# A change to a kernel

A Trainium2 kernel in raw Bass. Each change is traced through the code before it is run; then its result is given, and at the end why.

## The inputs

From the reference program:

~~~python
kernel_name = 'mk_metaformer_d4_conv_nchw256_r4_2789e0'
~~~

The reference program's inputs, by name, type and shape:

~~~text
x: float32 [4, 64, 16, 16]
L0_conv_W: float32 [64, 64]
L0_conv_b: float32 [64]
L0_ffn_Wr: float32 [64, 8]
L0_ffn_br: float32 [8]
L0_ffn_W1: float32 [8, 64, 128]
L0_ffn_b1: float32 [8, 128]
L0_ffn_W2: float32 [8, 128, 64]
L0_ffn_b2: float32 [8, 64]
L0_ffn_gamma: float32 [64]
L0_ffn_beta: float32 [64]
L1_conv_w1: float32 [64, 64, 1, 1]
L1_conv_b1: float32 [64]
L1_conv_w3: float32 [64, 64, 3, 3]
L1_conv_b3: float32 [64]
L1_conv_w5: float32 [64, 64, 5, 5]
L1_conv_b5: float32 [64]
L1_conv_wq: float32 [32, 64, 1, 1]
L1_conv_bq: float32 [32]
L1_conv_wk: float32 [32, 64, 1, 1]
L1_conv_bk: float32 [32]
L1_conv_wv: float32 [64, 64, 1, 1]
L1_conv_bv: float32 [64]
L1_conv_sigma: float32 []
L1_conv_ca_w1: float32 [4, 64, 1, 1]
L1_conv_ca_w2: float32 [64, 4, 1, 1]
L1_conv_sa_w: float32 [1, 2, 7, 7]
L1_conv_tail_w: float32 [64, 128, 1, 1]
L1_conv_tail_b: float32 [64]
L1_ffn_Wg: float32 [64, 8]
L1_ffn_bg: float32 [8]
L1_ffn_W1: float32 [8, 64, 256]
L1_ffn_b1: float32 [8, 256]
L1_ffn_W2: float32 [8, 256, 64]
L1_ffn_b2: float32 [8, 64]
L2_conv_conv_w: float32 [64, 256]
L2_conv_gamma: float32 [64]
L2_conv_beta: float32 [64]
L2_ffn_gate_w: float32 [64, 8]
L2_ffn_gate_b: float32 [8]
L2_ffn_W1: float32 [8, 64, 128]
L2_ffn_b1: float32 [8, 128]
L2_ffn_W2: float32 [8, 128, 64]
L2_ffn_b2: float32 [8, 64]
L3_conv_Wk: float32 [64, 64]
L3_conv_bk: float32 [64]
L3_conv_Wq: float32 [64, 64]
L3_conv_bq: float32 [64]
L3_conv_Wv: float32 [64, 64]
L3_conv_bv: float32 [64]
L3_conv_Wr: float32 [64, 64]
L3_conv_br: float32 [64]
L3_conv_w_dw: float32 [64, 2]
L3_ffn_gate_w: float32 [64, 8]
L3_ffn_gate_b: float32 [8]
L3_ffn_W1: float32 [8, 64, 128]
L3_ffn_b1: float32 [8, 128]
L3_ffn_W2: float32 [8, 128, 64]
L3_ffn_b2: float32 [8, 64]
~~~

## The kernel

This version passes the check below. Parts that the changes do not touch are left out, as marked.

~~~python
import math
import numpy as np
import concourse.bass as bass
from concourse import mybir
from contextlib import ExitStack
BATCH, CH, SIDE = 4, 64, 16
PIX = SIDE * SIDE
HALVES, INNER = 2, BATCH // 2
PART = HALVES * CH
COLS = INNER * PIX
TILES = COLS // 128
EXPERTS, TOP_K = 8, 2
HIDDEN = [128, 256, 128, 128]
# ... lines 14 to 33 left out
        at, spans[pack] = 0, {}
# ... lines 35 to 39 left out
def metaformer(nc, a):
    F32, F16, BF16 = mybir.dt.float32, mybir.dt.float16, mybir.dt.bfloat16
    ALU, ACT, AX = mybir.AluOpType, mybir.ActivationFunctionType, mybir.AxisListType.X
    mm, tr = nc.tensor.matmul, nc.tensor.transpose
    act = nc.scalar.activation
    V, G = nc.vector, nc.gpsimd
    SPANS, WIDTHS = pack_plan()
    with ExitStack() as ctx:
        def sb(name, shape, dt=F32):
            return ctx.enter_context(nc.sbuf_tensor(name, shape, dt))
        def sem(name):
            return ctx.enter_context(nc.semaphore(name))
        both = [ctx.enter_context(nc.psum_tensor(f"banks{2 * i}{2 * i + 1}", [128, 1024], F32)) for i in range(2)]
        bank = [both[i // 2][:, (i % 2) * 512:(i % 2 + 1) * 512] for i in range(4)]
# ... lines 54 to 74 left out
        normed = 3 * [sb(f"normed{k}", [PART, COLS]) for k in range(3)]
        x = [x_in] + (3 * [sb(f"x{k}", [PART, COLS]) for k in range(3)])[:8]
        split_x = [sb(f"split_x{h}", [128, COLS], F16) for h in range(HALVES)]
        padded = [sb(f"padded{h}", [128, INNER * PAD_SIDE * PAD_SIDE], F16) for h in range(HALVES)]
# ... lines 79 to 84 left out
        def P(p, name):
            o, w = SPANS[p][name]
            return pack[p][:, o:o + w]
        def chunk(t, j):
            return t[:, j * PIX:(j + 1) * PIX]
        def tile(t, i):
            return t[:, i * 128:(i + 1) * 128]
        names = """act_chain ao_ps att_exp att_in att_ps attn bn_ab bn_out bn_ps bn_rstd bn_stats bn_var
            borders_zero c_tok ca_cl ca_e ca_h ca_in ca_r ca_s cbam_done conv_done conv_loaded conv_out
            conv_split ctx_ps ctx_sb dist dve_chain e_key e_lev field_bias final_ps first_loaded gated_c
            gauss_loaded haar idle_work_zero k_ps l0_exp l0_exp_in l0_loaded l0_mixed l0_part l0_q l0_relu
# ... lines 96 to 107 stand in the diff
        def _(sp):
            sp.dma_start(x_in[:, :], a["x"]).then_inc(S["x_loaded"], 16)
            sp.dma_start(pack["l0"][:, :], a["pack_l0"]).then_inc(S["l0_loaded"], 16)
            sp.dma_start(stage[0][:, :], a["w1_0"]).then_inc(S["w1_loaded0"], 16)
            sp.dma_start(w2[0][:, :], a["w2_0"]).then_inc(S["w2_loaded0"], 16)
            sp.dma_start(conv5[:, :], a["conv5"]).then_inc(S["conv_loaded"], 16)
            sp.dma_start(conv3[:, :], a["conv3"]).then_inc(S["conv_loaded"], 16)
            sp.dma_start(conv1[:, :], a["conv1"]).then_inc(S["conv_loaded"], 16)
            sp.dma_start(stage[1][:, :], a["w1_1"]).then_inc(S["w1_loaded1"], 16)
            sp.dma_start(w2[1][:, :], a["w2_1"]).then_inc(S["w2_loaded1"], 16)
            sp.dma_start(toeplitz[:, :], a["toeplitz"]).then_inc(S["toeplitz_loaded"], 16)
# ... lines 119 to 123 left out
            sp.dma_start(pack["l3"][:, :], a["pack_l3"]).then_inc(S["l3_loaded"], 16)
            for j in range(INNER):
                sp.wait_ge(S["x_ready"], 2 * 8 + j + 1 - 2)
# ... lines 127 to 132 left out
        ekey, query, qtok = mixer[0], mixer[1], mixer[2:6]
        usum = sb("usum", [128, INNER])
        usum_wide = sb("usum_wide", [128, INNER * 128])
        l0 = {n: sb(f"l0_{n}", [128, 32]) for n in "logit shifted prob scaled shifted2 prob2 shifted3 exp3 picked".split()}
        l0_small = {n: sb(f"l0s_{n}", [128, 8]) for n in "peak sum inv load scale peak2 sum2 inv2 peak3 sum3 inv3".split()}
# ... lines 138 to 153 left out
        v_rows = sb("v_rows", [128, 8 * 65])
# ... lines 155 to 164 left out
        hpad = sb("hpad", [128, 2 * 10 * 16])
        bn = sb("bn", [128, 24])
        fbias = sb("fbias", [128, 8])
        peak = sb("peak", [128, 8])
        Z = sb("Z", [128, 8])
        iZ = sb("iZ", [128, 8])
        spare = [buf[:, i * COLS:(i + 1) * COLS] for buf in hidden for i in range(2)]
        elev, lap = spare[0:3], spare[3:5]
        spare = [buf[:, i * COLS:(i + 1) * COLS] for buf in (relu_sim, sq_sim) for i in range(4)]
        y_sb = spare
        tok = dict(zip("v l1 l2 ek e0 e1 e2 value".split(), spare))
# ... lines 176 to 184 stand in the diff
        NE = EXPERTS
        def grid(ap):
            return ap.rearrange("p (y x) -> p y x", x=SIDE)
        pads = [padded[h][:, :].rearrange("p (b y x) -> p b y x", b=INNER, y=PAD_SIDE) for h in range(2)]
        def spread_to(ap, n):
            g = ap.shape[1]
            return ap.unsqueeze(2).broadcast_to([ap.shape[0], g, n])
        def repeat(ap, n):
            return ap.unsqueeze(1).broadcast_to([ap.shape[0], n, ap.shape[1]])
        def g8(ap):
            return ap.rearrange("p (g e) -> p g e", e=8)
        class Steps:
            def __init__(self, eng, name):
                self.eng, self.sem, self.n = eng, S[name], 0
            def mark(self, ins):
                ins.then_inc(self.sem, 1)
                self.n += 1
                return self.n
            def link(self, ins):
                self.mark(ins)
                self.eng.wait_ge(self.sem, self.n)
# ... lines 206 to 215 left out
        def _(pe):
            def busy(n, out):
                cols = out.shape[-1]
                for _ in range(n):
                    mm(out, idle_work[:, 0:128], idle_work[:, 0:cols], start=True, stop=True)
# ... lines 221 to 230 left out
            def x_ready(k):
                return lambda j: pe.wait_ge(S["x_ready"], x_count(k, j))
            def experts(l, k):
                fc, base = fc_of[l], unit_base[l]
                if l:
                    pe.wait_ge(S["ln_out"], 2 * k + 2)
# ... lines 237 to 240 left out
                    last.then_inc(S["route_logits"], 1)
# ... lines 242 to 247 left out
                def wide(e):
                    if e == 0:
                        pe.wait_ge(S["route_rows"], l)
# ... lines 251 to 268 left out
                for u in range(units):
# ... lines 270 to 272 left out
                    at = e * HIDDEN[l] + f * 128
                    for h in range(HALVES):
                        out = both[u % 2][:, h * 512:(h + 1) * 512]
                        if u == 0:
                            pe.wait_ge(S["split_lo"], 4 * l + 2 * h + 2)
                            pe.wait_ge(S["split_hi"], 4 * l + 2 * h + 2)
# ... lines 279 to 300 left out
                last = mm(tile(bank[4], i), tile(normed[0], i), P("l0", "W"), start=True, stop=True)
            last.then_inc(S["l0_t"], 1)
            busy(4, bank[0][:, :])
            for j in range(INNER):
                pe.wait_ge(S["l0_xn"], j + 1)
                for h in range(HALVES):
                    for m in range(2):
                        at = j * PIX + m * 128
# ... lines 309 to 312 left out
            for j in range(INNER):
                pe.wait_ge(S["l0_simsq"], 2 * j + 2)
                for m in range(2):
                    for h in range(HALVES):
                        at = (2 * j + m) * 128 + 64 * h
# ... lines 318 to 349 left out
            last.then_inc(S["qk_done"], 1)
            pe.wait_ge(S["ca_in"], 1)
            mm(bank[3][0:8, 0:4], P("l1", "ca1"), stats[:, :], start=True, stop=True).then_inc(S["ca_h"], 1)
            for i in range(TILES):
                last = mm(tile(bank[2], i), tile(O, i), P("l1", "wv"), start=True, stop=True)
            last.then_inc(S["v_rows_ps"], 1)
            pe.wait_ge(S["small_loaded"], 64)
            pe.wait_ge(S["ca_r"], 1)
            mm(bank[3][:, 0:2], ca2[0:8, :], ca_in[:, :], start=True, stop=True).then_inc(S["ca_s"], 1)
            def distances(j):
                for h in range(HALVES):
                    for m in range(2):
                        at = j * PIX + m * 128
# ... lines 363 to 366 left out
            pe.wait_ge(S["qk_lin"], 4)
            pe.wait_ge(S["qk_sq"], 4)
            pe.wait_ge(S["pool_setup"], SETUP)
# ... lines 370 to 372 left out
                last = tr(tile(bank[3], i % 2 * 2 + i // 2), tile(gated, i), P("l0", "identity"))
            last.then_inc(S["c_tok"], 1)
            distances(1)
            pe.wait_ge(S["toeplitz_loaded"], 16)
            pe.wait_ge(S["v_rows"], 1)
            pe.wait_ge(S["sa_in"], 2)
            feats = sa_feat[:, :].rearrange("p (c b n h) -> p c n b h", c=2, b=INNER, n=2)
            for c in range(2):
                for n in range(2):
                    at = 8 * c + 4 * n
                    last = mm(bank[2][0:4, 0:PIX], sa_feat[:, at:at + 4], toeplitz[:, (2 * c + n) * PIX:(2 * c + n + 1) * PIX],
                              start=c + n == 0, stop=c + n == 2)
            last.then_inc(S["sa_ps"], 1)
            pe.wait_ge(S["qk_sb"], 1)
            for j in range(INNER):
                pe.wait_ge(S["attn"], 2 * j + 2)
                for r in range(4):
                    for m in range(2):
                        for h in range(HALVES):
                            i = 2 * j + h
                            at = i * 512 + m * PIX + r
# ... lines 394 to 398 left out
                if j == 0:
                    busy(6, bank[3][:, :])
                    pe.wait_ge(S["sa_map"], 1)
# ... lines 402 to 404 left out
                    last.then_inc(S["sa_bc"], 1)
            pe.wait_ge(S["cbam_done"], 1)
            for j in range(INNER):
                mm(bank[2 + j][:, 0:PIX], P("l1", "tail0"), chunk(cbam, j), start=True, stop=False)
                pe.wait_ge(S["nonlocal_in"], j + 1)
                mm(bank[2 + j][:, 0:PIX], P("l1", "tail1"), chunk(nonlocal_, j), start=False, stop=True)\
                    .then_inc(S["tail"], 1)
            norm(4, x[3], x_ready(3))
            experts(1, 4)
            norm(5, x[4], x_ready(4))
            pe.wait_ge(S["l2_loaded"], 16)
            pe.wait_ge(S["ln_out"], 12)
            mm(bank[0][:, :], P("l2", "w0"), normed[5][:, :], start=True, stop=True).then_inc(S["w0_ps"], 1)
            pe.wait_ge(S["haar"], 3)
            for i in range(3):
                last = mm(bank[1][:, 0:128], P("l2", f"w{i + 1}"), detail[:, i * 128:(i + 1) * 128],
                          start=i == 0, stop=i == 2)
            last.then_inc(S["z_ps"], 1)
            busy(18, bank[3][:, :])
            pe.wait_ge(S["bn_stats"], 1)
            mm(bank[2][:, 0:2], P("l2", "pair_mean"), bn[:, 6:8], start=True, stop=True).then_inc(S["bn_ps"], 1)
            busy(14, bank[3][:, :])
            norm(6, x[5], x_ready(5))
            experts(2, 6)
            norm(7, x[6], x_ready(6))
            U = normed[7]
            pe.wait_ge(S["l3_loaded"], 16)
            pe.wait_ge(S["gauss_loaded"], 16)
            pe.wait_ge(S["ln_out"], 16)
            for i in range(TILES):
# ... lines 435 to 443 stand in the diff
                    last = mm(bank[4 + j][:, :], tile(tok["v"], 2 * j + n), gauss[:, n * 512:(n + 1) * 512],
# ... lines 445 to 494 stand in the diff
                mm(bank[1 + j][:, 0:PIX], mix_bd[:, j * 128:(j + 1) * 128], chunk(query, j), start=True, stop=True)\
                    .then_inc(S["final_ps"], 1)
            norm(8, x[7], x_ready(7))
            experts(3, 8)
        @block.scalar
        def _(sc):
            sc.dma_start(pack["first"][:, :], a["pack_first"]).then_inc(S["first_loaded"], 16)
            nc.scalar.preload_act_table_set("natural_log_exp_and_others")
            st = Steps(sc, "act_chain")
            def norm(k):
                eps = P("first", "eps6" if LN_EPS[k] == 1e-6 else "eps5")
                for j in range(INNER):
                    sc.wait_ge(S["ln_centered"], 2 * k + j + 1)
                    act(chunk(squares, j), bank[4 + j][:, 0:PIX], ACT.Square).then_inc(S["ln_squared"], 1)
                for j in range(INNER):
                    sc.wait_ge(S["ln_variance"], 2 * k + j + 1)
                    st.link(act(chunk(log_var, j), bank[6 + j][:, 0:PIX], ACT.Ln, bias=eps))
                    act(chunk(rstd, j), chunk(log_var, j), ACT.Exp, scale=-0.5).then_inc(S["ln_rstd"], 1)
            def split(k, l):
                for h in range(HALVES):
                    for j in range(INNER):
                        if h == 0:
                            sc.wait_ge(S["ln_out"], 2 * k + j + 1)
                        act(chunk(split_x[h], j)[64 * h:64 * h + 64, :], chunk(normed[k], j)[64 * h:64 * h + 64, :],
                            ACT.Copy).then_inc(S["split_hi"], 1)
                nc.scalar.preload_act_table_set("gelu_and_others")
            def tanh_half(out, in_):
                return act(out, in_, ACT.Tanh, scale=0.5)
            def experts(l, between):
                fc, base = fc_of[l], unit_base[l]
                between(-1)
                for u in range(NE * fc):
                    e, f = divmod(u, fc)
                    sc.wait_ge(S["moe_hidden"], base + u + 1)
                    if u >= 3:
                        sc.wait_ge(S["moe_y"], base + u - 2)
                    act(hidden[u % 3][:, :], both[u % 2][:, :], ACT.Gelu,
                        bias=P(f"l{l}", "e_b1")[:, e * fc + f:e * fc + f + 1]).then_inc(S["moe_gelu"], 1)
                    between(u)
                    if u and u % fc == 0:
                        e = u // fc - 1
                        sc.wait_ge(S["moe_y"], base + u)
                        act(y_sb[e], bank[4 + e % 2][:, :], ACT.Identity, bias=P(f"l{l}", "e_b2")[:, e:e + 1])\
                            .then_inc(S["moe_y_sb"], 1)
                if l:
                    sc.wait_ge(S["moe_wide"], NE * l)
                    act(last_wide[:, :], bank[7][:, :], ACT.Copy).then_inc(S["last_wide"], 1)
                nc.scalar.preload_act_table_set("natural_log_exp_and_others")
            def route_exp(l):
                def step(u):
                    if u < 0:
                        sc.wait_ge(S["route_shift"], l)
                        tanh_half(rt["exp"][:, :], rt["shifted"][:, :]).then_inc(S["route_exp"], 1)
                return step
            sc.wait_ge(S["first_loaded"], 16)
            norm(0)
            for j in range(INNER):
                act(chunk(rs2, j), chunk(log_var, j), ACT.Exp, scale=-1.0).then_inc(S["l0_rs2"], 1)
            for j in range(INNER):
                sc.wait_ge(S["l0_q"], j + 1)
                st.link(act(chunk(lognorm, j), chunk(qnorm, j), ACT.Ln, scale=float(CH)))
                act(chunk(rnorm, j), chunk(lognorm, j), ACT.Exp, scale=-0.5).then_inc(S["l0_rn"], 1)
            for i in range(BATCH):
                sc.wait_ge(S["l0_sim"], i + 1)
# ... lines 559 to 561 left out
            def image_routing(u):
                if u in (-1, 2, 3):
                    n = (-1, 2, 3).index(u)
                    sc.wait_ge(S["l0_exp_in"], n + 1)
                    a_in, a_out = (("shifted", "prob"), ("shifted2", "prob2"), ("shifted3", "exp3"))[n]
                    tanh_half(l0[a_out][:, :], l0[a_in][:, :]).then_inc(S["l0_exp"], 1)
# ... lines 568 to 570 left out
            for j in range(INNER):
                sc.wait_ge(S["ln_out"], 2 * 3 + j + 1)
                for h in range(HALVES):
                    act(pads[h][64 * h:64 * h + 64, j, 2:2 + SIDE, 2:2 + SIDE],
                        grid(chunk(normed[3], j)[64 * h:64 * h + 64, :]), ACT.Copy).then_inc(S["v_hi"], 1)
            sc.wait_ge(S["conv_done"], 1)
            sc.wait_ge(S["pool_setup"], SETUP)
            for j in range(INNER):
                act(chunk(O, j), chunk(bank[0], j), ACT.Identity, bias=conv_b[:, 0:1], accum_out=stats[:, j:j + 1])\
                    .then_inc(S["conv_out"], 1)
            sc.wait_ge(S["qk_sb"], 1)
            for h in range(HALVES):
                act(R[h][32:64, :], QK[64 * h:64 * h + 32, :], ACT.Square).then_inc(S["qk_sq"], 1)
                act(L[h][64:96, :], QK[64 * h + 32:64 * h + 64, :], ACT.Square).then_inc(S["qk_sq"], 1)
            sc.wait_ge(S["ca_cl"], 1)
            act(ca[:, 2:4], ca[:, 0:2], ACT.Exp, scale=-1.0).then_inc(S["ca_e"], 1)
            sc.wait_ge(S["neg_scale"], 1)
            for i in range(BATCH):
                sc.wait_ge(S["dist"], i + 1)
                cut = slice(i * 512, (i + 1) * 512)
                st.link(act(simil[:, cut], bank[4 + i][:, :], ACT.Exp, scale=neg_scale[:, 0:1]))
                act(attn[:, cut], simil[:, cut], ACT.Exp, bias=P("first", "minus_one")).then_inc(S["attn"], 1)
                if i == 2:
                    sc.wait_ge(S["sa_cl"], 1)
                    act(sa[:, PIX:2 * PIX], sa[:, 0:PIX], ACT.Exp, scale=-1.0).then_inc(S["sa_exp"], 1)
            norm(4)
            split(4, 1)
            experts(1, route_exp(1))
            norm(5)
            sc.wait_ge(S["bn_var"], 1)
            st.link(act(bn[:, 12:13], bn[:, 11:12], ACT.Ln, bias=P("first", "eps5")))
            act(bn[:, 13:14], bn[:, 12:13], ACT.Exp, scale=-0.5).then_inc(S["bn_rstd"], 1)
            sc.wait_ge(S["bn_ab"], 2)
            for j in range(INNER):
                act(chunk(bn_relu, j), chunk(bn_in, j), ACT.Relu, bias=bn[:, 16:17], scale=bn[:, 14:15])\
                    .then_inc(S["bn_out"], 1)
            norm(6)
# ... lines 608 to 613 stand in the diff
                    .then_inc(S["e_key"], 1)
            for j in range(INNER):
                act(chunk(elev[0], j), chunk(normed[7], j), ACT.Exp, bias=fbias[:, 2 + 3 * j:3 + 3 * j],
                    accum_out=Z[:, 2 + 3 * j:3 + 3 * j]).then_inc(S["e_lev"], 1)
            for j in range(INNER):
                sc.wait_ge(S["field_bias"], 3 + j)
                for v in range(2):
# ... lines 621 to 633 stand in the diff
        @block.vector
        def _(ve):
            st = Steps(ve, "dve_chain")
            TT, TS, STT = V.tensor_tensor, V.tensor_scalar, V.scalar_tensor_tensor
            def rmax(out, in_):
                return V.tensor_reduce(out, in_, AX, ALU.max)
            def rsum(out, in_):
                return V.tensor_reduce(out, in_, AX, ALU.add)
            def norm(k):
                for j in range(INNER):
                    ve.wait_ge(S["ln_rstd"], 2 * k + j + 1)
                    TT(chunk(normed[k], j), bank[4 + j][:, 0:PIX], chunk(rstd, j), ALU.mult).then_inc(S["ln_out"], 1)
            def split(k, l):
                for h in range(HALVES):
                    for j in range(INNER):
                        ve.wait_ge(S["split_hi"], 4 * l + 2 * h + j + 1)
                        here, other = slice(64 * h, 64 * h + 64), slice(64 - 64 * h, 128 - 64 * h)
                        TT(chunk(split_x[h], j)[other, :], chunk(normed[k], j)[here, :], chunk(split_x[h], j)[here, :],
                           ALU.subtract).then_inc(S["split_lo"], 1)
            def first_of(values, peak, n, rank, out):
                c = lambda name: rt[name][:, 0:n]
                s = lambda name: rs_[name][:, 0:n // 8]
                st.link(TT(g8(c("eq")), g8(values), spread_to(peak, 8), ALU.is_equal))
                st.link(TT(c("r"), c("eq"), rank[:, 0:n], ALU.mult))
                st.link(rmax(s("at"), g8(c("r"))))
                st.link(TT(g8(out), g8(c("r")), spread_to(s("at"), 8), ALU.is_equal))
            def without_first(values, n):
                st.link(STT(rt["rest"][:, 0:n], rt["oh1"][:, 0:n], -3e38, values, ALU.mult, ALU.add))
                st.link(rmax(rs_["peak2"][:, 0:n // 8], g8(rt["rest"][:, 0:n])))
# ... lines 663 to 666 left out
            def route(l):
                p = f"l{l}"
                ve.wait_ge(S["route_logits"], l)
                st.link(TT(g8(rt["logit"][:, :]), g8(bank[7][:, 0:64]), repeat(P(p, "router_b"), 8), ALU.add))
                st.link(rmax(rs_["peak"][:, :], g8(rt["logit"][:, :])))
                TT(g8(rt["shifted"][:, :]), g8(rt["logit"][:, :]), spread_to(rs_["peak"][:, :], 8), ALU.subtract)\
                    .then_inc(S["route_shift"], 1)
                ve.wait_ge(S["route_shift"], l)
# ... lines 675 to 678 left out
                ve.wait_ge(S["route_exp"], l)
# ... lines 680 to 700 left out
                TT(part[2], g8(rt["rem"][:, :]), part[1], ALU.subtract).then_inc(S["route_parts"], 1)
                ve.wait_ge(S["route_transposed"], l)
                V.tensor_copy(rows[:, :], bank[7][0:48, :].bitcast(BF16)[:, 0:COLS]).then_inc(S["route_rows"], 1)
            def experts(l):
# ... lines 705 to 722 left out
                for j in range(INNER):
                    ve.wait_ge(st.sem, st.n - 1 + j)
                    TT(chunk(x[2 * l + 2], j), chunk(term[1], j), chunk(rest, j), ALU.add).then_inc(S["x_ready"], 1)
            V.memset(idle_work[:, :], 0.0).then_inc(S["idle_work_zero"], 1)
            ve.wait_ge(S["w1_loaded0"], 16)
            V.tensor_copy(w1_hi[0][:, :], stage[0][:, :]).then_inc(S["w1_split0"], 1)
            ve.wait_ge(S["w1_split0"], 1)
            TT(w1_lo[0][:, :], stage[0][:, :], w1_hi[0][:, :], ALU.subtract).then_inc(S["w1_split0"], 1)
# ... lines 731 to 750 left out
            for j in range(INNER):
                ve.wait_ge(S["ln_rstd"], 2 * 1 + j + 1)
                STT(chunk(normed[1], j), bank[4 + j][:, 0:PIX], 1.0, chunk(rstd, j), ALU.mult, ALU.mult,
                    accum_out=usum[:, j:j + 1]).then_inc(S["ln_out"], 1)
# ... lines 755 to 854 left out
            ve.wait_ge(S["qk_sb"], 1)
            for h in range(HALVES):
                V.tensor_copy(R[h][0:32, :], QK[64 * h:64 * h + 32, :]).then_inc(S["qk_lin"], 1)
                TS(L[h][0:32, :], QK[64 * h + 32:64 * h + 64, :], -2.0, None, ALU.mult).then_inc(S["qk_lin"], 1)
            ve.wait_ge(S["ca_s"], 1)
            TS(ca[:, 0:2], bank[3][:, 0:2], -80.0, None, ALU.max).then_inc(S["ca_cl"], 1)
            ve.wait_ge(S["v_rows_ps"], 1)
            TT(v_rows[:, :].rearrange("p (g c) -> p g c", c=65)[:, :, 0:64],
               bank[2][:, :].rearrange("p (g c) -> p g c", c=64), repeat(P("l1", "bv_row"), 8), ALU.add)\
                .then_inc(S["v_rows"], 1)
# ... lines 865 to 867 left out
            for j in range(INNER):
                TS(chunk(gated, j), chunk(O, j), ca[:, 6 + j:7 + j], None, ALU.mult).then_inc(S["gated_c"], 1)
            ve.wait_ge(S["c_tok"], 1)
            by_group = bank[3][:, :].rearrange("p (g c) -> p g c", c=64)
            rmax(sa_feat[:, 8:16], by_group).then_inc(S["sa_in"], 1)
            st.link(rsum(sa_feat[:, 0:8], by_group))
            TS(sa_feat[:, 0:8], sa_feat[:, 0:8], 1.0 / CH, None, ALU.mult).then_inc(S["sa_in"], 1)
            ve.wait_ge(S["sa_ps"], 1)
            TS(sa[:, 0:PIX], bank[2][0:4, 0:PIX], -80.0, None, ALU.max).then_inc(S["sa_cl"], 1)
            ve.wait_ge(S["sa_exp"], 1)
            st.link(TS(sa[:, 2 * PIX:3 * PIX], sa[:, PIX:2 * PIX], 1.0, None, ALU.add))
            V.reciprocal(sa[:, 3 * PIX:4 * PIX], sa[:, 2 * PIX:3 * PIX]).then_inc(S["sa_map"], 1)
            def normalise(j):
                ve.wait_ge(S["ao_ps"], j + 1)
                got = bank[j][:, 0:4 * 65].rearrange("p (r c) -> p r c", c=65)
# ... lines 883 to 888 left out
            ve.wait_ge(S["sa_bc"], 1)
            TT(cbam[:, :], bank[3][:, :], gated[:, :], ALU.mult).then_inc(S["cbam_done"], 1)
            normalise(1)
            for j in range(INNER):
                ve.wait_ge(S["tail"], j + 1)
                STT(chunk(x[3], j), bank[2 + j][:, 0:PIX], P("l1", "tail_b"), chunk(x[2], j), ALU.add, ALU.add)\
                    .then_inc(S["x_ready"], 1)
# ... lines 896 to 900 left out
            ve.wait_ge(S["ln_out"], 12)
# ... lines 902 to 907 left out
            ve.wait_ge(st.sem, m1)
            TT(det[0], df[:, :, :, 0], df[:, :, :, 1], ALU.add).then_inc(S["haar"], 1)
            TT(det[2], df[:, :, :, 0], df[:, :, :, 1], ALU.subtract).then_inc(S["haar"], 1)
            ve.wait_ge(st.sem, m2)
            TT(det[1], sm[:, :, :, 0], sm[:, :, :, 1], ALU.subtract).then_inc(S["haar"], 1)
            ve.wait_ge(S["z_ps"], 1)
# ... lines 914 to 918 left out
            for b in range(2):
                r = slice(8 * b, 8 * b + 8)
                st.mark(STT(hp[:, b, 1:9, 0::2], zp[:, r, 1:9], 3.0, zp[:, r, 0:8], ALU.mult, ALU.add))
                st.mark(STT(hp[:, b, 1:9, 1::2], zp[:, r, 1:9], 3.0, zp[:, r, 2:10], ALU.mult, ALU.add))
            ve.wait_ge(st.sem, st.n)
            st.mark(V.tensor_copy(hp[:, :, 0, :], hp[:, :, 1, :]))
            st.link(V.tensor_copy(hp[:, :, 9, :], hp[:, :, 8, :]))
            for b in range(2):
                up = chunk(upsampled, b).rearrange("p (y t x) -> p y t x", t=2, x=SIDE)
                st.mark(STT(up[:, :, 0, :], hp[:, b, 1:9, :], 3.0, hp[:, b, 0:8, :], ALU.mult, ALU.add))
                st.mark(STT(up[:, :, 1, :], hp[:, b, 1:9, :], 3.0, hp[:, b, 2:10, :], ALU.mult, ALU.add))
            ve.wait_ge(st.sem, st.n)
            ve.wait_ge(S["w0_ps"], 1)
            st.link(TT(bn_in[:, :], bank[0][:, :], upsampled[:, :], ALU.add))
            st.link(V.bn_stats(bn[:, 0:6], bn_in[:, :]))
            V.bn_aggr(bn[:, 6:8], bn[:, 0:6]).then_inc(S["bn_stats"], 1)
            ve.wait_ge(S["bn_ps"], 1)
            ve.wait_ge(S["bn_stats"], 1)
            st.link(V.tensor_copy(bn[:, 8:10], bank[2][:, 0:2]))
            st.link(TT(bn[:, 10:11], bn[:, 6:7], bn[:, 8:9], ALU.subtract))
            STT(bn[:, 11:12], bn[:, 10:11], bn[:, 10:11], bn[:, 9:10], ALU.mult, ALU.add).then_inc(S["bn_var"], 1)
            st.link(TS(bn[:, 15:16], bn[:, 8:9], -1.0, None, ALU.mult))
            ve.wait_ge(S["l2_loaded"], 16)
            ve.wait_ge(S["bn_rstd"], 1)
            TT(bn[:, 14:15], bn[:, 13:14], P("l2", "gamma"), ALU.mult).then_inc(S["bn_ab"], 1)
            ve.wait_ge(S["bn_ab"], 1)
            STT(bn[:, 16:17], bn[:, 15:16], bn[:, 14:15], P("l2", "beta"), ALU.mult, ALU.add).then_inc(S["bn_ab"], 1)
            for j in range(INNER):
                ve.wait_ge(S["bn_out"], j + 1)
                TT(chunk(x[5], j), chunk(bn_relu, j), chunk(x[4], j), ALU.add).then_inc(S["x_ready"], 1)
            norm(6)
            split(6, 2)
# ... lines 951 to 995 stand in the diff
            for h in range(HALVES):
                V.tensor_copy(diag(ctx_bd, h), diag(bank[5], h)).then_inc(S["ctx_sb"], 1)
            ve.wait_ge(S["e_key"], 2)
# ... lines 999 to 1027 stand in the diff
                    .then_inc(S["x_ready"], 1)
            norm(8)
            split(8, 3)
            route(3)
            experts(3)
        @block.gpsimd
        def _(po):
            po.dma_start(pack["l1"][:, :], a["pack_l1"]).then_inc(S["l1_loaded"], 16)
            po.dma_start(select[:, :], a["select"]).then_inc(S["small_loaded"], 16)
            po.dma_start(ident16[:, :], a["identity16"]).then_inc(S["small_loaded"], 16)
            po.dma_start(ca2[:, :], a["ca2"]).then_inc(S["small_loaded"], 16)
            po.dma_start(spread[:, :], a["spread"]).then_inc(S["small_loaded"], 16)
            setup = Steps(po, "pool_setup")
            for h in range(HALVES):
                G.memset(padded[h][:, :], 0.0).then_inc(S["borders_zero"], 1)
                po.wait_ge(S["borders_zero"], h + 1)
            for h in range(HALVES):
                setup.link(G.memset(R[h][64:96, :], 1.0))
                setup.link(G.memset(L[h][32:64, :], 1.0))
            setup.link(G.memset(v_rows[:, :].rearrange("p (g c) -> p g c", c=65)[:, :, 64:65], 1.0))
            setup.link(G.memset(ctx_bd[:, :], 0.0))
            setup.link(G.memset(mix_bd[:, :], 0.0))
            po.wait_ge(S["l1_loaded"], 16)
            G.tensor_tensor(sig2[:, :], P("l1", "cb1"), P("l1", "cb3"), ALU.add).then_inc(S["pool_chain"], 1)
            po.wait_ge(S["pool_chain"], 1)
            setup.link(G.tensor_tensor(conv_b[:, :], sig2[:, :], P("l1", "cb5"), ALU.add))
            po.wait_ge(S["conv_loaded"], 48)
            taps = conv5[:, :].rearrange("p (y x o) -> p y x o", y=5, x=5)
            t3 = conv3[:, :].rearrange("p (y x o) -> p y x o", y=3, x=3)
            for y in range(3):
                G.tensor_tensor(taps[:, 1 + y, 1:4, :], taps[:, 1 + y, 1:4, :], t3[:, y, :, :], ALU.add)\
                    .then_inc(S["pool_chain"], 1)
            po.wait_ge(S["pool_chain"], 4)
            G.tensor_tensor(taps[:, 2, 2, :], taps[:, 2, 2, :], conv1[:, :], ALU.add).then_inc(S["pool_chain"], 1)
            po.wait_ge(S["pool_chain"], 5)
            G.tensor_copy(conv_hi[:, :], conv5[:, :]).then_inc(S["conv_split"], 1)
            po.wait_ge(S["conv_split"], 1)
            G.tensor_tensor(conv_lo[:, :], conv5[:, :], conv_hi[:, :], ALU.subtract).then_inc(S["conv_split"], 1)
            po.wait_ge(S["l0_loaded"], 16)
            po.wait_ge(S["x_ready"], 2)
            G.tensor_scalar(x1_beta[:, :], x[1][:, :], P("l0", "beta"), None, ALU.add).then_inc(S["l0_x1b"], 1)
            def split_weights(l):
                po.wait_ge(S[f"w1_loaded{l}"], 16)
                G.tensor_copy(w1_hi[l][:, :], stage[l][:, :]).then_inc(S[f"w1_split{l}"], 1)
                po.wait_ge(S[f"w1_split{l}"], 1)
                G.tensor_tensor(w1_lo[l][:, :], stage[l][:, :], w1_hi[l][:, :], ALU.subtract)\
                    .then_inc(S[f"w1_split{l}"], 1)
            split_weights(1)
            po.wait_ge(S["l0_weight"], 2)
            po.wait_ge(S["ln_out"], 4)
            for e in range(L0_SHARE):
                po.wait_ge(S["moe_y_sb"], e + 1)
                for j in range(INNER):
                    G.tensor_scalar(chunk(term[1], j), chunk(y_sb[e], j), l0_weight[:, j * 8 + e:j * 8 + e + 1], None,
                                    ALU.mult).then_inc(S["l0_part"], 1)
                po.wait_ge(S["l0_part"], 3 * e + 2)
                G.tensor_tensor(term[0][:, :], (term[0] if e else normed[1])[:, :], term[1][:, :], ALU.add)\
                    .then_inc(S["l0_part"], 1)
                po.wait_ge(S["l0_part"], 3 * e + 3)
            split_weights(2)
            split_weights(3)
            po.wait_ge(S["l3_loaded"], 16)
            G.tensor_tensor(bias_out[:, :], P("l3", "br"), P("l3", "dw0"), ALU.mult).then_inc(S["pool_setup"], 1)
            G.tensor_tensor(wr_scaled[:, :], P("l3", "wr"), P("l3", "dw0_row"), ALU.mult).then_inc(S["pool_setup"], 1)
            def accumulate(l):
                before = SUM_ON_POOL * (l - 1)
                for e in range(SUM_ON_POOL):
                    if e:
                        po.wait_ge(S["moe_total"], before + e)
# ... lines 1097 to 1104 stand in the diff
    r, c = m.shape
    out = np.zeros((2 * r, 2 * c), m.dtype)
    out[:r, :c] = m
    out[r:, c:] = m
    return out
def _column(v):
    return _stacked_rows(v.reshape(-1, 1))
def _row(v):
    return np.tile(v.reshape(1, -1), (128, 1))
def _gauss_levels():
    maps, low = [], np.eye(PIX)
# ... lines 1116 to 1134 left out
def kernel(**inputs):
# ... lines 1136 to 1152 left out
    tail = v["L1_conv_tail_w"][:, :, 0, 0]
# ... lines 1154 to 1204 left out
    at = np.arange(SIDE)[:, None] - np.arange(SIDE)[None, :] + 15
# ... lines 1206 to 1216 left out
    got = _run(nc, [sent], core_ids=[0]).results[0]["out_x"]
    return got.reshape(2, 64, 2, PIX).transpose(0, 2, 1, 3).reshape(4, 64, SIDE, SIDE)
~~~

## The check

Each version is built for the chip and then run in the instruction-level simulator with its race detector on. The run must end, and the outputs must be finite and agree with the reference within bounds. A version can fail by a data race, a semaphore race, a deadlock, NaN or inf, wrong values, a read of memory that it has not written, or a refusal by the build. The simulator fills memory that was never written with NaN and refuses most reads of bytes that still belong to an earlier tile. The race detector takes semaphore waits and drains, with what follows from them, as order. Queue order serves between TensorE's matmuls and transposes, except in the row-tile case below; on another engine it does not order a compute instruction's write after an earlier compute instruction's read, whatever the distance. It also counts as data races, when nothing orders them, two engines on one PSUM bank and 32-partition quadrant, reads included; two matmuls from different row tiles of one tiling mode into one bank and quadrant; and two Pool instructions in which different Q7 cores both read or both write the same 16 partitions, the cores being counted from each operand's start partition. A wait on an engine's compute instruction covers its earlier compute instructions. Most reads of SBUF or PSUM bytes last written under another tensor's name are refused, padding included.

## Change 1, to the kernel above

~~~diff
--- before.py
+++ after.py
@@ -96,12 +96,12 @@
             l0_rn l0_rs2 l0_sim l0_simsq l0_t l0_t_rows l0_term l0_weight l0_x1b l0_xn l1_loaded l2_loaded
             l3_loaded lap_ps lap_sb last_wide ln_centered ln_out ln_rstd ln_squared ln_variance mix_ps mix_w
             moe_gelu moe_hidden moe_term moe_total moe_wide moe_y moe_y_sb neg_scale nonlocal_in out_stored
-            pool_chain pool_setup q_exp q_in q_ps q_sb qc_ps qc_sb qk_done qk_lin qk_sb qk_sq route_exp
-            route_logits route_logits0 route_parts route_rows route_shift route_transposed sa_bc sa_cl
-            sa_exp sa_in sa_map sa_ps small_loaded split_hi split_lo tail toeplitz_loaded tok_a tok_d tok_ps
-            usum_ready v3_ps v3_rows v_hi v_lo v_rows v_rows_ps vtok vtok_ps w0_ps w1_loaded0 w1_loaded1
-            w1_loaded2 w1_loaded3 w1_split0 w1_split1 w1_split2 w1_split3 w2_loaded0 w2_loaded1 w2_loaded2
-            w2_loaded3 x_loaded x_ready z_ps""".split()
+            pool_chain pool_setup q_exp q_in q_inv q_max q_ps q_sb qc_ps qc_sb qk_done qk_lin qk_sb qk_sq
+            route_exp route_logits route_logits0 route_parts route_rows route_shift route_transposed sa_bc
+            sa_cl sa_exp sa_in sa_map sa_ps small_loaded split_hi split_lo tail toeplitz_loaded tok_a tok_d
+            tok_ps usum_ready v3_ps v3_rows v_hi v_lo v_rows v_rows_ps vtok vtok_ps w0_ps w1_loaded0
+            w1_loaded1 w1_loaded2 w1_loaded3 w1_split0 w1_split1 w1_split2 w1_split3 w2_loaded0 w2_loaded1
+            w2_loaded2 w2_loaded3 x_loaded x_ready z_ps""".split()
         S = {n: sem(n) for n in names}
         block = ctx.enter_context(nc.Block())
         @block.sync
@@ -176,9 +176,9 @@
         qs = sb("qs", [128, 24])
         ctx_bd = sb("ctx_bd", [128, 256])
         mix_bd = sb("mix_bd", [128, 256])
-        att = [sb(f"att{i}", [128, 6 * 64]) for i in range(4)]
-        att_s = sb("att_s", [128, 24])
-        att_sum = sb("att_sum", [128, 128])
+        att_exp = sb("att_exp", [128, 6 * 64])
+        att_peak, att_bias, att_z, att_inv = (sb(f"att_{n}", [128, 6]) for n in "peak bias z inv".split())
+        mix_sum = sb("mix_sum", [128, 128])
         wr_scaled = sb("wr_scaled", [128, 64])
         bias_out = sb("bias_out", [128, 1])
         SETUP = 10
@@ -435,9 +435,6 @@
                 last = tr(tile(bank[3], i), tile(U, i), P("l0", "identity"))
             last.then_inc(S["vtok_ps"], 1)
             mm(bank[0][:, :], P("l3", "wk"), U[:, :], start=True, stop=True).then_inc(S["k_ps"], 1)
-            for i in range(TILES):
-                last = mm(tile(bank[1], i), tile(U, i), P("l3", "wq"), start=True, stop=True)
-            last.then_inc(S["q_ps"], 1)
             pe.wait_ge(S["vtok"], 1)
             for j in range(INNER):
                 for n in range(2):
@@ -445,50 +442,55 @@
                               start=n == 0, stop=n == 1)
                 last.then_inc(S["lap_ps"], 1)
             for i in range(TILES):
-                last = mm(tile(bank[2], i), tile(U, i), P("l3", "wv"), start=True, stop=True)
-            last.then_inc(S["v3_ps"], 1)
-            def to_tokens(b, src, n):
+                last = mm(tile(bank[1], i), tile(U, i), P("l3", "wq"), start=True, stop=True)
+            last.then_inc(S["q_ps"], 1)
+            def to_tokens(b, src):
                 for i in range(TILES):
                     last = tr(tile(bank[b], i), tile(src, i), P("l0", "identity"))
                 last.then_inc(S["tok_ps"], 1)
             pe.wait_ge(S["e_key"], 2)
-            to_tokens(0, ekey, 1)
+            to_tokens(0, ekey)
+            for i in range(TILES):
+                last = mm(tile(bank[2], i), tile(U, i), P("l3", "wv"), start=True, stop=True)
+            last.then_inc(S["v3_ps"], 1)
             pe.wait_ge(S["e_lev"], 2)
-            to_tokens(6, elev[0], 2)
-            pe.wait_ge(S["lap_sb"], 2)
-            to_tokens(7, lap[0], 3)
+            to_tokens(6, elev[0])
+            pe.wait_ge(S["lap_sb"], 4)
+            to_tokens(7, lap[0])
             pe.wait_ge(S["v3_rows"], 1)
-            to_tokens(2, lap[1], 4)
+            to_tokens(2, lap[1])
             pe.wait_ge(S["e_lev"], 6)
-            to_tokens(3, elev[1], 5)
-            to_tokens(4, elev[2], 6)
-            busy(5, bank[5][:, :])
-            pe.wait_ge(S["q_sb"], 1)
-            for i in range(TILES):
-                last = tr(tile(bank[1], i), tile(qtok[3], i), P("l0", "identity"))
-            last.then_inc(S["qc_ps"], 1)
-            pe.wait_ge(S["tok_a"], 2)
+            to_tokens(3, elev[1])
+            to_tokens(4, elev[2])
+            pe.wait_ge(S["tok_a"], 1)
             for j in range(INNER):
                 for n in range(2):
                     i = 2 * j + n
                     last = mm(bank[5][:, j * 128:(j + 1) * 128], tile(tok["value"], i), tile(tok["ek"], i),
                               start=n == 0, stop=n == 1)
             last.then_inc(S["ctx_ps"], 1)
+            busy(2, bank[0][:, :])
             pe.wait_ge(S["tok_a"], 4)
             pe.wait_ge(S["tok_d"], 2)
             for j in range(INNER):
                 for v, (en, ln) in enumerate((("e0", "v"), ("e1", "l1"), ("e2", "l2"))):
                     for n in range(2):
-                        i = 2 * j + n
-                        last = mm(bank[6 + j][:, v * 128:(v + 1) * 128], tile(tok[en], i), tile(tok[ln], i),
-                                  start=n == 0, stop=n == 1)
+                        for h in range(HALVES):
+                            at = (2 * j + n) * 128 + 64 * h
+                            last = mm(bank[6 + j][64 * h:64 * h + 64, v * 64:(v + 1) * 64], tok[en][:, at:at + 64],
+                                      tok[ln][:, at:at + 64], start=n == 0, stop=n == 1)
                 last.then_inc(S["att_ps"], 1)
-            pe.wait_ge(S["ctx_sb"], 2)
-            for j in range(INNER):
-                last = mm(bank[0][:, j * 64:(j + 1) * 64], ctx_bd[:, j * 128:(j + 1) * 128], wr_scaled[:, :],
-                          start=True, stop=True)
-            last.then_inc(S["mix_ps"], 1)
-            busy(24, bank[3][:, :])
+                if j == 0:
+                    pe.wait_ge(S["ctx_sb"], 2)
+                    for b in range(INNER):
+                        last = mm(bank[0][:, b * 64:(b + 1) * 64], ctx_bd[:, b * 128:(b + 1) * 128], wr_scaled[:, :],
+                                  start=True, stop=True)
+                    last.then_inc(S["mix_ps"], 1)
+            pe.wait_ge(S["q_sb"], 1)
+            for i in range(TILES):
+                last = tr(tile(bank[1], i), tile(qtok[3], i), P("l0", "identity"))
+            last.then_inc(S["qc_ps"], 1)
+            busy(8, bank[3][:, :])
             pe.wait_ge(S["qc_sb"], 1)
             for j in range(INNER):
                 pe.wait_ge(S["mix_w"], 2 * j + 2)
@@ -608,6 +610,8 @@
             split(6, 2)
             experts(2, route_exp(2))
             norm(7)
+            sc.wait_ge(S["vtok_ps"], 1)
+            act(tok["v"][:, :], bank[3][:, :], ACT.Copy).then_inc(S["vtok"], 1)
             for j in range(INNER):
                 sc.wait_ge(S["field_bias"], 2)
                 act(chunk(ekey, j), chunk(bank[0], j), ACT.Exp, bias=fbias[:, j:j + 1], accum_out=Z[:, j:j + 1])\
@@ -621,13 +625,19 @@
                     c = 2 + 3 * j + 1 + v
                     act(chunk(elev[1 + v], j), chunk(lap[v], j), ACT.Exp, bias=fbias[:, c:c + 1],
                         accum_out=Z[:, c:c + 1]).then_inc(S["e_lev"], 1)
-            sc.wait_ge(S["q_in"], 1)
-            act(qtok[2][:, :], qtok[1][:, :], ACT.Exp).then_inc(S["q_exp"], 1)
             for n, (b, name) in enumerate(((0, "ek"), (6, "e0"), (3, "e1"), (4, "e2"))):
+                if n == 2:
+                    sc.wait_ge(S["q_in"], 1)
+                    act(qtok[2][:, :], qtok[1][:, :], ACT.Exp).then_inc(S["q_exp"], 1)
                 sc.wait_ge(S["tok_ps"], (1, 2, 5, 6)[n])
                 act(tok[name][:, :], bank[b][:, :], ACT.Copy).then_inc(S["tok_a"], 1)
-            sc.wait_ge(S["att_in"], 1)
-            act(att[2][:, :], att[1][:, :], ACT.Exp).then_inc(S["att_exp"], 1)
+            for j in range(INNER):
+                sc.wait_ge(S["att_in"], j + 1)
+                for v in range(3):
+                    c = 3 * j + v
+                    act(att_exp[:, c * 64:(c + 1) * 64], bank[6 + j][:, v * 64:(v + 1) * 64], ACT.Exp,
+                        scale=iZ[:, 2 + c:3 + c], bias=att_bias[:, c:c + 1], accum_out=att_z[:, c:c + 1])\
+                        .then_inc(S["att_exp"], 1)
             norm(8)
             split(8, 3)
             experts(3, route_exp(3))
@@ -951,45 +961,38 @@
             route(2)
             experts(2)
             norm(7)
-            ve.wait_ge(S["l3_loaded"], 16)
-            ve.wait_ge(S["vtok_ps"], 1)
-            V.tensor_copy(tok["v"][:, :], bank[3][:, :]).then_inc(S["vtok"], 1)
             pairs = lambda t: t.rearrange("p (b n) -> p b n", b=INNER)
             pk = lambda c: peak[:, c:c + 3 * (INNER - 1) + 1:3]
+            ve.wait_ge(S["ln_out"], 16)
+            st.link(rmax(pk(2), pairs(normed[7][:, :])))
+            TS(fbias[:, 2:2 + 4:3], pk(2), -1.0, None, ALU.mult).then_inc(S["field_bias"], 1)
+            ve.wait_ge(S["l3_loaded"], 16)
             ve.wait_ge(S["k_ps"], 1)
             st.link(rmax(peak[:, 0:2], pairs(bank[0][:, :])))
             st.link(TS(peak[:, 0:2], peak[:, 0:2], P("l3", "bk"), None, ALU.add))
             STT(fbias[:, 0:2], peak[:, 0:2], -1.0, P("l3", "bk").broadcast_to([128, 2]), ALU.mult, ALU.add)\
                 .then_inc(S["field_bias"], 1)
-            ve.wait_ge(S["ln_out"], 16)
-            st.link(rmax(pk(2), pairs(normed[7][:, :])))
-            TS(fbias[:, 2:2 + 4:3], pk(2), -1.0, None, ALU.mult).then_inc(S["field_bias"], 1)
-            ve.wait_ge(S["q_ps"], 1)
-            g64 = lambda t: t.rearrange("p (g c) -> p g c", c=64)
-            st.link(TT(g64(qtok[0][:, :]), g64(bank[1][:, :]), repeat(P("l3", "bq_row"), 8), ALU.add))
-            st.link(rmax(qs[:, 0:8], g64(qtok[0][:, :])))
-            TT(g64(qtok[1][:, :]), g64(qtok[0][:, :]), spread_to(qs[:, 0:8], 64), ALU.subtract).then_inc(S["q_in"], 1)
             for j in range(INNER):
                 ve.wait_ge(S["lap_ps"], j + 1)
                 c = 2 + 3 * j + 1
                 st.mark(rmax(peak[:, c:c + 2], pairs(bank[4 + j][:, :])))
                 for v in range(2):
-                    ins = V.tensor_copy(chunk(lap[v], j), chunk(bank[4 + j], v))
-                    (ins.then_inc(S["lap_sb"], 1) if v else st.link(ins))
+                    V.tensor_copy(chunk(lap[v], j), chunk(bank[4 + j], v)).then_inc(S["lap_sb"], 1)
                 ve.wait_ge(st.sem, st.n)
-                ve.wait_ge(S["lap_sb"], j + 1)
+                ve.wait_ge(S["lap_sb"], 2 * j + 2)
                 TS(fbias[:, c:c + 2], peak[:, c:c + 2], -1.0, None, ALU.mult).then_inc(S["field_bias"], 1)
+            ve.wait_ge(S["q_ps"], 1)
+            g64 = lambda t: t.rearrange("p (g c) -> p g c", c=64)
+            st.link(TT(g64(qtok[0][:, :]), g64(bank[1][:, :]), repeat(P("l3", "bq_row"), 8), ALU.add))
+            rmax(qs[:, 0:8], g64(qtok[0][:, :])).then_inc(S["q_max"], 1)
             ve.wait_ge(S["v3_ps"], 1)
             TT(g64(tok["value"][:, :]), g64(bank[2][:, :]), repeat(P("l3", "bv_row"), 8), ALU.add).then_inc(S["v3_rows"], 1)
-            ve.wait_ge(S["q_exp"], 1)
-            st.link(rsum(qs[:, 8:16], g64(qtok[2][:, :])))
-            st.link(V.reciprocal(qs[:, 16:24], qs[:, 8:16]))
-            TT(g64(qtok[3][:, :]), g64(qtok[2][:, :]), spread_to(qs[:, 16:24], 64), ALU.mult).then_inc(S["q_sb"], 1)
             for n, (b, name) in enumerate(((7, "l1"), (2, "l2"))):
                 ve.wait_ge(S["tok_ps"], 3 + n)
                 V.tensor_copy(tok[name][:, :], bank[b][:, :]).then_inc(S["tok_d"], 1)
-            ve.wait_ge(S["qc_ps"], 1)
-            V.tensor_copy(query[:, :], bank[1][:, :]).then_inc(S["qc_sb"], 1)
+            ve.wait_ge(S["q_exp"], 1)
+            st.link(rsum(qs[:, 8:16], g64(qtok[2][:, :])))
+            V.reciprocal(qs[:, 16:24], qs[:, 8:16]).then_inc(S["q_inv"], 1)
             ve.wait_ge(S["pool_setup"], SETUP)
             ve.wait_ge(S["ctx_ps"], 1)
             diag = lambda t, h: t[64 * h:64 * h + 64, 0:256].rearrange("p (b c) -> p b c", b=2)[:, :, 64 * h:64 * h + 64]
@@ -999,29 +1002,34 @@
             ve.wait_ge(S["e_lev"], 6)
             st.link(V.reciprocal(iZ[:, :], Z[:, :]))
             for j in range(INNER):
+                c = slice(3 * j, 3 * j + 3)
                 ve.wait_ge(S["att_ps"], j + 1)
+                st.link(rmax(att_peak[:, c], g64(bank[6 + j][:, 0:192])))
+                STT(att_bias[:, c], att_peak[:, c], -1.0, iZ[:, 2 + 3 * j:5 + 3 * j], ALU.mult, ALU.mult)\
+                    .then_inc(S["att_in"], 1)
+                if j == 0:
+                    ve.wait_ge(S["mix_ps"], 1)
+                    for b in range(INNER):
+                        st.mark(TS(mix_sum[:, b * 64:(b + 1) * 64], bank[0][:, b * 64:(b + 1) * 64], iZ[:, b:b + 1], None,
+                                   ALU.mult))
+            for j in range(INNER):
+                c = slice(3 * j, 3 * j + 3)
+                ve.wait_ge(S["att_exp"], 3 * j + 3)
+                st.mark(TT(g64(att_exp[:, j * 192:(j + 1) * 192]), g64(att_exp[:, j * 192:(j + 1) * 192]),
+                           repeat(P("l3", "dw1_row"), 3), ALU.mult))
+                st.link(V.reciprocal(att_inv[:, c], att_z[:, c]))
+                mine = mix_sum[:, j * 64:(j + 1) * 64]
+                for v in range(3):
+                    e, inv = att_exp[:, (3 * j + v) * 64:(3 * j + v + 1) * 64], att_inv[:, 3 * j + v:3 * j + v + 1]
+                    if v < 2:
+                        st.link(STT(mine, e, inv, mine, ALU.mult, ALU.add))
                 for h in range(HALVES):
                     r = slice(64 * h, 64 * h + 64)
-                    got = bank[6 + j][r, 0:384].rearrange("p (v c) -> p v c", v=3)[:, :, 64 * h:64 * h + 64]
-                    st.mark(TT(att[0][r, j * 192:(j + 1) * 192].rearrange("p (v c) -> p v c", v=3), got,
-                               spread_to(iZ[r, 2 + 3 * j:5 + 3 * j], 64), ALU.mult))
-            ve.wait_ge(st.sem, st.n)
-            st.link(rmax(att_s[:, 0:6], g64(att[0][:, :])))
-            TT(g64(att[1][:, :]), g64(att[0][:, :]), spread_to(att_s[:, 0:6], 64), ALU.subtract).then_inc(S["att_in"], 1)
-            ve.wait_ge(S["att_exp"], 1)
-            st.link(rsum(att_s[:, 6:12], g64(att[2][:, :])))
-            st.link(V.reciprocal(att_s[:, 12:18], att_s[:, 6:12]))
-            st.link(TT(g64(att[3][:, :]), g64(att[2][:, :]), spread_to(att_s[:, 12:18], 64), ALU.mult))
-            for j in range(INNER):
-                st.link(rsum(att_sum[:, j * 64:(j + 1) * 64],
-                             att[3][:, j * 192:(j + 1) * 192].rearrange("p (v c) -> p c v", v=3)))
-            st.link(TT(g64(att_sum[:, :]), g64(att_sum[:, :]), repeat(P("l3", "dw1_row"), 2), ALU.mult))
-            ve.wait_ge(S["mix_ps"], 1)
-            for j in range(INNER):
-                for h in range(HALVES):
-                    r = slice(64 * h, 64 * h + 64)
-                    STT(mix_bd[r, j * 128 + 64 * h:j * 128 + 64 * h + 64], bank[0][r, j * 64:(j + 1) * 64],
-                        iZ[r, j:j + 1], att_sum[r, j * 64:(j + 1) * 64], ALU.mult, ALU.add).then_inc(S["mix_w"], 1)
+                    STT(mix_bd[r, j * 128 + 64 * h:j * 128 + 64 * h + 64], e[r, :], inv[r, :], mine[r, :],
+                        ALU.mult, ALU.add).then_inc(S["mix_w"], 1)
+                if j == 0:
+                    ve.wait_ge(S["qc_ps"], 1)
+                    V.tensor_copy(query[:, :], bank[1][:, :]).then_inc(S["qc_sb"], 1)
             for j in range(INNER):
                 ve.wait_ge(S["final_ps"], j + 1)
                 STT(chunk(x[7], j), bank[1 + j][:, 0:PIX], bias_out[:, 0:1], chunk(x[6], j), ALU.add, ALU.add)\
@@ -1097,8 +1105,17 @@
                     po.wait_ge(S["moe_term"], (NE - 1) * (l - 1) + e + 1)
                     G.tensor_tensor(total[:, :], (total if e else x[2 * l + 1])[:, :], term[e % 3][:, :], ALU.add)\
                         .then_inc(S["moe_total"], 1)
-            for l in (1, 2, 3):
-                accumulate(l)
+            accumulate(1)
+            accumulate(2)
+            g64 = lambda t: t.rearrange("p (g c) -> p g c", c=64)
+            po.wait_ge(S["q_max"], 1)
+            G.tensor_tensor(g64(qtok[1][:, :]), g64(qtok[0][:, :]), spread_to(qs[:, 0:8], 64), ALU.subtract)\
+                .then_inc(S["q_in"], 1)
+            po.wait_ge(S["q_exp"], 1)
+            po.wait_ge(S["q_inv"], 1)
+            G.tensor_tensor(g64(qtok[3][:, :]), g64(qtok[2][:, :]), spread_to(qs[:, 16:24], 64), ALU.mult)\
+                .then_inc(S["q_sb"], 1)
+            accumulate(3)
 def _stacked_rows(m):
     return np.concatenate([m, m], axis=0)
 def _both_halves(m):
~~~

### Trace

1. Hunks in diff order.
   - Names: semaphores `q_inv` and `q_max` are added.
   - Buffers: `att` (four), `att_s` and `att_sum` go. `att_exp`, `att_peak/bias/z/inv` and `mix_sum` come.
   - PE: the q matmul (bank 1) moves after lap, and v3 (bank 2) moves after `to_tokens(0)`. `lap_sb` is waited to 4 and `tok_a` to 1. The attention matmuls become 64-wide per half, mix (bank 0) goes between j=0 and j=1, and the qc transposes go last.
   - ACT: takes `tok["v"]` from bank 3. `q_exp` moves inside the token copies. Six exps read banks 6/7 with `accum_out`.
   - DVE: the field biases are reordered, `lap_sb` counts two per j, and the softmax is rebuilt.
   - Pool: takes the q subtraction and the q product, between `accumulate(2)` and `accumulate(3)`.

2. Names and space. `att_exp` is now both a tensor and a semaphore; `v_rows` in the passing code is both as well. The old buffers held 4*1536+96+512 = 6752 bytes per partition and the new ones hold 1536+4*24+512 = 2144, so space shrinks. Removed names: the DVE hunk drops every `att[...]`, `att_s` and `att_sum` use, and no printed line keeps one.

3. Is `tok["v"]` on ACT ordered? ACT does `sc.wait_ge(S["vtok_ps"], 1)` and copies bank 3; PE waits `vtok` 1 before lap. The bytes are `spare[0]`, also `y_sb[0]`, read by earlier term work. PE reaches `vtok_ps` after `ln_out` 16, which DVE posts after `experts(2)`, so those reads precede the copy. Bank 3 is next written by `to_tokens(3, elev[1])`, long after `vtok`.

4. Field bias. DVE now increments first for columns 2 and 5, then for 0 and 1. ACT waits 2 before its first exp, so both are in. The lap iterations bring 3 and 4, and ACT waits `3 + j`. The first part needs only `normed[7]`, behind `ln_out` 16; `P("l3", "bk")` stays behind `l3_loaded`. The lambdas `pairs` and `pk` are defined above their first use.

5. `lap_sb`. For j=0 the two copies give 2 and DVE waits 2; for j=1 they give 4 and it waits 4. PE waits 4 before `to_tokens(7)`. Can PE overwrite banks 4 and 5 while `rmax` reads them? That `rmax` precedes the copies on DVE, and a wait on an engine's compute instruction covers its earlier compute instructions. Bank 4 (`elev[2]`) and bank 5 (ctx) are therefore free.

6. Bank 0. k is read by DVE `rmax`, then by ACT exps behind `field_bias` 2. PE overwrites after `e_key` 2. ACT copies it out as "ek" (`tok_a` 1). PE waits `tok_a` 1, runs ctx in bank 5, then `busy(2, bank[0])`: the ACT read is over. Is 1 enough for ctx? It reads `ek`, copy number 1, and `value`, covered by the `v3_rows` wait. Mix then writes bank 0, and DVE reads it after `mix_ps`.

7. The q path across engines. DVE links the add into `qtok[0]`, then `rmax` posts `q_max`. Pool waits it, writes `qtok[1]`, posts `q_in`. ACT writes `qtok[2]`, posts `q_exp`. DVE waits `q_exp`, links the sum, and the reciprocal posts `q_inv`. Pool waits `q_exp` and `q_inv`, writes `qtok[3]`, posts `q_sb`. PE waits it and transposes into bank 1; DVE's read of bank 1 preceded `q_max`. Pool's operands are all SBUF, as the Trainium skill's PSUM page requires of GpSimd. The two Pool instructions write different tensors, with semaphore waits between. What `mixer` aliases is left out; the Pool writes follow DVE's `q_max`, so DVE's earlier work is behind them.

8. Could this ring stall? ACT at n=2 waits `q_in` after the `tok_ps` 1 and 2 copies; Pool needs only `accumulate(2)` and `q_max`. DVE waits `tok_ps` 3 and 4 before `q_exp`. PE produces those from `lap_sb` 4, `v3_rows` 1 and `e_lev` 2, none of which needs `q_in`. PE's `e_lev` 6 comes from ACT exps placed before n=0. `tok_ps` 5 and 6 then free ACT's n=2 and n=3. No cycle here.

9. Attention matmuls. With j=0, v=0: n=0,h=0 writes bank 6 partitions 0-63 with start; n=0,h=1 writes 64-127 with start; n=1 then accumulates both. Does the second start clear the first half's bits? The skill's PSUM page makes the zero region the bank times the quadrants written: 0-1 against 2-3, disjoint. The v=1 start comes after v=0 is complete, so its partial sums are finished. Last trip, j=1, v=2: columns 128-191 of bank 7. K is 128 everywhere, so there is one row tile. `at = (2*j+n)*128 + 64*h` picks the same diagonal block the old code cut out. Banks 6 and 7 were last read as `e0` (`tok_a` 2) and `l1` (`tok_d` 1); PE waits 4 and 2.

10. Attention handoff. DVE waits `att_ps` 1, reads bank 6[0:192] as three groups, links, then writes `att_bias` and posts `att_in` 1. ACT then reads bank 6, and DVE does not return to it. PE meanwhile writes banks 0 and 7. For j=1 the same holds on bank 7 with counts 2 and 2. `iZ` was linked before, and its source `Z` is behind `e_key` 2 and `e_lev` 6.

11. Deadlock over mix? PE after `att_ps` 1 waits `ctx_sb` 2, which DVE posted before its attention loop. DVE waits `mix_ps` after `att_in` 1; PE posts it before j=1's matmuls. DVE then waits `att_ps` 2. No cycle.

12. Values. Exp gives exp(raw*iZ - peak*iZ); `iZ` is positive, so the raw maximum is the scaled maximum. `accum_out` takes the sum before DVE multiplies in place by `dw1_row`, which waits `att_exp` 3, then 6. Then `mine` = ctx*iZ + e0*inv0 + e1*inv1, each linked, and v=2 is added while writing `mix_bd`. After the v loop `e` and `inv` hold v=2, the intended slice. The old sum over v times `dw1_row` is the same algebra. The marked `mix_sum` writes fall under j=1's `st.link(rmax...)`.

13. Finish. `mix_w` reaches 2 after j=0 and 4 after j=1. DVE waits `qc_ps` after j=0, and PE reaches it needing only `q_sb`. PE waits `qc_sb` before writing bank 1, so the query copy is over; bank 2 was freed by `tok_d` 2, and `busy(8, bank[3])` by `tok_a` 4. `mix_bd`'s zeros come through `pool_setup` 10: 4+1+1+1+1+2. `norm(8)` needs `x[7]`, which DVE posts after its `att_exp` 6 wait, so banks 6 and 7 are free of ACT.

14. Weighing. No fault stands. The riskiest new access is ACT reading banks 6 and 7 beside DVE, closed by `sc.wait_ge(S["att_in"], j + 1)`; next is Pool writing `qtok`, closed by `q_max` and `q_inv`. The residue is aliasing in left-out lines. The forecast is a pass.

Verdict before the run: it passes the check (chance of passing: 88 in 100).

### Result

The version passed the check.

## Why change 1 passed

A near version failed with a data race:

~~~text
RaceCondition: Single-core race (core 0)
READ(hidden1) without proper synchronization with prior op WRITE(hidden1) which is DVE instruction #261, but this READ is only synchronized with DVE instructions through #258.
Prior Instruction I-2041 : DVE TensorCopy out=[dt.float32@hidden1_set+768:[[1024, 128], [1, 256]]] in=[dt.float32@bank5_set:[[512, 128], [1, 256]]]  update:S[lap_sb]++1
Current Instruction I-890 :  PE Matmult out=[dt.float32@bank7_set+256:[[512, 128], [1, 128]]] in=[dt.float32@pack_l0_set:[[426, 128], [1, 128]], dt.float32@hidden1_set+768:[[1024, 128], [1, 128]]] start_tensor_calc=True stop_tensor_calc=True is_transpose=True tile_size=(128, 128) tile_position=(0, 0) 
~~~

From that version to this one:

~~~diff
--- before.py
+++ after.py
@@ -456,5 +456,5 @@
             pe.wait_ge(S["e_lev"], 2)
             to_tokens(6, elev[0])
-            pe.wait_ge(S["lap_sb"], 2)
+            pe.wait_ge(S["lap_sb"], 4)
             to_tokens(7, lap[0])
             pe.wait_ge(S["v3_rows"], 1)
~~~

Most easily broken is the `lap_sb` count. The old loop posted one increment per `j`, after `v=1`. The new loop posts one on every copy, `V.tensor_copy(chunk(lap[v], j), chunk(bank[4 + j], v)).then_inc(S["lap_sb"], 1)`, so 2 x 2 = 4 in all. `pe.wait_ge(S["lap_sb"], 4)` before `to_tokens(7, lap[0])` therefore covers every lap write.

The near version kept 2, which the two copies of `j=0` alone meet. The message agrees. By `spare`, `lap[0]` is hidden1 from element 512, and `chunk(lap[0], 1)` starts at 768. That is the copy from bank5 (`j=1`, `v=0`), DVE #261. PE was synchronized only through #258, and its transpose of `tile(lap[0], 2)` reads the same 768, into bank7 at 256.

The rule, from the code and the message: a read of another engine's compute write is covered by a wait whose count includes the increment of the write itself or of a later compute instruction on that engine, not by one that earlier increments alone meet. The fault is an uncovered cross-engine read after write, so on the chip it could return old bytes (not run). In the kernel before the change, 2 was right because the second increment came after both `j=1` copies.

The trace in hindsight. Step 5 decided it: it counted "For j=0 the two copies give 2" and "for j=1 they give 4", then tied them to `PE waits 4`. One clause is false without effect: step 2 says the DVE hunk drops every `att[...]` use, but the ACT hunk drops `act(att[2][:, :], att[1][:, :], ACT.Exp)`; no printed use remains, as it concluded. Step 14 named the attention reads of banks 6 and 7 as riskiest; the near run shows how close the `lap_sb` count lay, and step 5 had closed it. Step 7 left the aliases of `mixer` to left-out lines; the pass leaves no checker complaint there. Recounted: 6752 and 2144 bytes, and `pool_setup` 4+1+1+1+1+2 = 10.

To carry over. When a loop changes how many increments it posts per trip, recount every wait on that semaphore, on each engine, against the increment of the last write that the waiter's read needs.
